# Whole transformer block in raw engine code: layernorm, rotary causal attention with split-bf16 scores, and a SiLU gate, scheduled from one shared step list

A Trainium2 kernel in raw Bass, reviewed for correctness before it was run.

## The reference

~~~python
import numpy as np
import jax
import jax.numpy as jnp
def _softmax(x, axis=-1):
    return jax.nn.softmax(x, axis=axis)
def _gelu(x):
    return jax.nn.gelu(x, approximate=True)
def _silu(x):
    return jax.nn.silu(x)
def _sigmoid(x):
    return jax.nn.sigmoid(x)
def _layernorm(x, axis=-1, eps=1e-05):
    m = jnp.mean(x, axis=axis, keepdims=True)
    v = jnp.var(x, axis=axis, keepdims=True)
    return (x - m) / jnp.sqrt(v + eps)
def _scatter_add(tgt, idx, src, axis=0):
    return tgt.at[idx].add(src)
def _segment_sum(src, seg, n):
    return jax.ops.segment_sum(src, seg, n)
kernel_name = 'mk_recurrent_d1_jaxref_r8_216fce'
def setup_inputs(seed: int=0):
    np.random.seed(seed)
    _w = jnp.asarray
    def _L0_attn_setup():
        import jax, jax.numpy as jnp
        import numpy as np
        B, T, C, H = (2, 256, 256, 16)
        HD = C // H
        BASE = 10000.0
        def _rope_tables(seq_len, d):
            p = jnp.arange(d // 2, dtype=jnp.float32)
            theta = jnp.power(BASE, -2.0 ** p / d)
            pos = jnp.arange(1, seq_len + 1, dtype=jnp.float32)[:, None]
            c = pos * theta
            ang = jnp.concatenate([c, c], axis=-1)
            return (jnp.cos(ang), jnp.sin(ang))
        def _rope(x):
            d = x.shape[-1]
            cos, sin = _rope_tables(x.shape[-2], d)
            half = d // 2
            x_rot = jnp.concatenate([-x[..., half:], x[..., :half]], axis=-1)
            return x * cos + x_rot * sin
        key = jax.random.key(seed)
        k1, k2, k3 = jax.random.split(key, 3)
        x = jax.random.normal(k1, (B, T, C), dtype=jnp.float32)
        Wqkv = jax.random.normal(k2, (3 * C, C), dtype=jnp.float32) * 0.02
        bqkv = jnp.zeros((3 * C,), dtype=jnp.float32)
        Wo = jax.random.normal(k3, (C, C), dtype=jnp.float32) * 0.02
        bo = jnp.zeros((C,), dtype=jnp.float32)
        return {'x': x, 'Wqkv': Wqkv, 'bqkv': bqkv, 'Wo': Wo, 'bo': bo}
    _L0_attn_in = _L0_attn_setup()
    def _L0_ffn_setup():
        import math
        import jax, jax.numpy as jnp
        import numpy as np
        DIM = 256
        RANK = 8
        B, T = (4, 512)
        def _orthogonal(key, n):
            a = jax.random.normal(key, (n, n), dtype=jnp.float32)
            q, r = jnp.linalg.qr(a)
            q = q * jnp.sign(jnp.diagonal(r))[None, :]
            return q
        key = jax.random.key(seed)
        kx, kf = jax.random.split(key)
        x = jax.random.normal(kx, (B, T, DIM), dtype=jnp.float32)
        fkeys = jax.random.split(kf, RANK)
        factors = jnp.stack([_orthogonal(fkeys[r], DIM) * (r + 1) ** (-0.5) for r in range(RANK)])
        bias = jnp.zeros((DIM,), dtype=jnp.float32)
        return {'x': x, 'factors': factors, 'bias': bias}
    _L0_ffn_in = _L0_ffn_setup()
    _d = {'L0_attn_x': _L0_attn_in['x'], 'L0_attn_Wqkv': _L0_attn_in['Wqkv'], 'L0_attn_bqkv': _L0_attn_in['bqkv'], 'L0_attn_Wo': _L0_attn_in['Wo'], 'L0_attn_bo': _L0_attn_in['bo'], 'L0_ffn_factors': _L0_ffn_in['factors'], 'L0_ffn_bias': _L0_ffn_in['bias']}
    _x0 = _d['L0_attn_x']
    _d['L0_attn_x'] = jax.random.normal(jax.random.fold_in(jax.random.key(seed), 1), (4, 512, 256), dtype=_x0.dtype)
    del _x0
    return _d
def reference(L0_attn_x, L0_attn_Wqkv, L0_attn_bqkv, L0_attn_Wo, L0_attn_bo, L0_ffn_factors, L0_ffn_bias):
    def _L0_attn_ref(x, Wqkv, bqkv, Wo, bo):
        import jax, jax.numpy as jnp
        import numpy as np
        B, T, C, H = (2, 256, 256, 16)
        HD = C // H
        BASE = 10000.0
        def _rope_tables(seq_len, d):
            p = jnp.arange(d // 2, dtype=jnp.float32)
            theta = jnp.power(BASE, -2.0 ** p / d)
            pos = jnp.arange(1, seq_len + 1, dtype=jnp.float32)[:, None]
            c = pos * theta
            ang = jnp.concatenate([c, c], axis=-1)
            return (jnp.cos(ang), jnp.sin(ang))
        def _rope(x):
            d = x.shape[-1]
            cos, sin = _rope_tables(x.shape[-2], d)
            half = d // 2
            x_rot = jnp.concatenate([-x[..., half:], x[..., :half]], axis=-1)
            return x * cos + x_rot * sin
        b, t, c = x.shape
        qkv = x @ Wqkv.T + bqkv
        q, k, v = jnp.split(qkv, 3, axis=-1)
        def to_heads(z):
            return z.reshape(b, t, H, HD).transpose(0, 2, 1, 3)
        q, k, v = (to_heads(q), to_heads(k), to_heads(v))
        q = _rope(q)
        k = _rope(k)
        scale = 1.0 / jnp.sqrt(jnp.float32(HD))
        att = jnp.einsum('bhqd,bhkd->bhqk', q, k) * scale
        causal = jnp.tril(jnp.ones((t, t), dtype=bool))
        att = jnp.where(causal, att, -jnp.inf)
        att = jax.nn.softmax(att, axis=-1)
        y = jnp.einsum('bhqk,bhkd->bhqd', att, v)
        y = y.transpose(0, 2, 1, 3).reshape(b, t, c)
        y = y @ Wo.T + bo
        return y
    def _L0_ffn_ref(x, factors, bias):
        import math
        import jax, jax.numpy as jnp
        import numpy as np
        DIM = 256
        RANK = 8
        B, T = (4, 512)
        def _orthogonal(key, n):
            a = jax.random.normal(key, (n, n), dtype=jnp.float32)
            q, r = jnp.linalg.qr(a)
            q = q * jnp.sign(jnp.diagonal(r))[None, :]
            return q
        rank = factors.shape[0]
        mixed = jnp.einsum('btd,rde->bte', x, factors)
        mixed = mixed / math.sqrt(rank) + bias
        return mixed
    x = L0_attn_x
    xn = _layernorm(x, axis=-1)
    s = _L0_attn_ref(xn, L0_attn_Wqkv, L0_attn_bqkv, L0_attn_Wo, L0_attn_bo)
    g = _silu(_L0_ffn_ref(xn, L0_ffn_factors, L0_ffn_bias))
    x = x + s * g
    return x
_drawn_inputs = setup_inputs
def setup_inputs(seed=0):
    import zlib
    import numpy as np
    out = dict(_drawn_inputs(seed))
    spreads = {'L0_attn_bqkv': (0.0, 0.754), 'L0_attn_bo': (0.0, 0.397), 'L0_ffn_bias': (0.0, 0.8)}
    factors = {'L0_attn_Wqkv': 8.0, 'L0_attn_Wo': 4.974}
    for name, (base, spread) in spreads.items():
        noise = np.random.default_rng([zlib.crc32(name.encode()), seed]).standard_normal(out[name].shape)
        drawn = base * np.exp(spread * noise) if base else spread * noise
        out[name] = jnp.asarray(drawn.astype(out[name].dtype))
    for name, factor in factors.items():
        out[name] = (out[name] * factor).astype(out[name].dtype)
    return out
~~~

## The kernel

A first version; none has passed the check yet.

The kernel computes x + attention(LN(x)) * silu(ffn(LN(x))) for four batches, with five hand-synchronised engine programs that all walk one static list of steps. Rotated q and k are each split into three bf16 parts, and six part products are stacked along the contraction, so that bf16 matmuls give near-fp32 scores. A first pass finds each row's maximum. Its negative enters the second score matmul as two extra contraction rows, and a ones column in v yields the softmax denominator. The next batches' projections and maxima and the previous batch's output are interleaved with the current batch's attention.

~~~python
from contextlib import ExitStack
import numpy as np
import concourse.bass as bass
from concourse import mybir
ALU = mybir.AluOpType
ACT = mybir.ActivationFunctionType
AX_X = mybir.AxisListType.X
F32 = mybir.dt.float32
BF16 = mybir.dt.bfloat16
P = 128
B, T, C = 4, 512, 256
H, HD = 16, 16
HALF = HD // 2
RANK = 8
QT = T // P
KC = C // P
GROUPS = H // 4
PAIRS = H // 2
EPS = 1e-5
MASKED = -1e30
Q_PARTS = (0, 0, 1, 1, 0, 2)
K_PARTS = (0, 1, 0, 1, 2, 0)
DOT_ROWS = len(Q_PARTS) * HD
SHIFT_ROWS = 2
ROWS = DOT_ROWS + SHIFT_ROWS
SCORE_BANKS = 3
EXP_BANKS = 2
WORK_BANKS = 2
X_SLOTS = 3
PROB_SLOTS = 4
MAX_CHUNKS = 11
EXP_CHUNKS = 5
def max_chunk(group, c):
    h = 4 * group
    if c < 4:
        return 3, [h + c]
    if c < 8:
        return 2, [h + c - 4]
    if c < 10:
        return 1, [h + 2 * (c - 8), h + 2 * (c - 8) + 1]
    return 0, [h, h + 1, h + 2, h + 3]
def exp_chunk(pair, c):
    h = 2 * pair
    if c < 2:
        return [(h + c, 0, 0)]
    if c < 4:
        return [(h + c - 2, 1, 0), (h + c - 2, 3, 3 * P)]
    return [(h, 2, 0), (h + 1, 2, 2 * P)]
def prob_place(head, key_tile):
    for c in range(EXP_CHUNKS):
        for h, j, col in exp_chunk(head // 2, c):
            if (h, j) == (head, key_tile):
                return c, col
def projection_steps(b):
    s = [("normalise", b, 0), ("turn_x", b, 0), ("turn_x", b, 1)]
    s += [("project_qk", b, 0), ("project_qk", b, 1), ("rotate", b, 0), ("high", b, 0),
          ("project_qk", b, 2), ("project_qk", b, 3), ("rest", b, 0), ("middle", b, 0),
          ("rotate", b, 1), ("high", b, 1), ("low", b, 0), ("rest", b, 1), ("middle", b, 1),
          ("low", b, 1)]
    return s
def value_steps(b):
    return [("project_vg", b, t) for t in range(QT)] + [("gate_exp", b, 0), ("gate", b, 0)]
def stack_steps(b):
    return [("stack", b, 0), ("stack", b, 1)]
def max_steps(b):
    return [("maxima", b, i) for i in range(GROUPS * MAX_CHUNKS)] + [("shift", b, 0)]
def attention_steps(b):
    s = []
    for pair in range(PAIRS):
        for c in range(EXP_CHUNKS):
            s.append(("scores", b, pair * EXP_CHUNKS + c))
            g = pair // 2 - 1
            if pair % 2 == 0 and g >= 0:
                if c == 1:
                    s.append(("values", b, g))
                if c == 3:
                    s.append(("take_o", b, g))
            if pair % 2 == 1 and g >= 0 and c == 0:
                s.append(("turn_o", b, g))
    g = GROUPS - 1
    return s + [("values", b, g), ("take_o", b, g), ("turn_o", b, g)]
def output_steps(b):
    return [("turn_y", b, 0), ("turn_y", b, 1), ("project_o", b, 0), ("project_o", b, 1)]
def merge(main, side, share):
    out, k = [], 0
    for i, step in enumerate(main):
        out.append(step)
        want = min(len(side), int(np.ceil(len(side) * (i + 1) / (len(main) * share))))
        out += side[k:want]
        k = max(k, want)
    return out + side[k:]
def plan():
    steps = [("load", 0, 0), ("load", 1, 0)] + projection_steps(0) + stack_steps(0)
    steps += value_steps(0) + projection_steps(1)
    steps += max_steps(0) + stack_steps(1)
    for b in range(B):
        side = output_steps(b - 1) if b else []
        if b + 1 < B:
            side += value_steps(b + 1)
        if b + 2 < B:
            side += [("load", b + 2, 0)] + projection_steps(b + 2)
        if b + 1 < B:
            side += max_steps(b + 1)
        steps += merge(attention_steps(b), side, 0.93)
        if b + 2 < B:
            steps += stack_steps(b + 2)
    return steps + output_steps(B - 1)
WORK_KINDS = ("turn_x", "project_qk", "project_vg", "shift", "turn_o", "turn_y", "project_o")
def block_kernel(nc, x, wqk, bqk, wv, wo, factors, bias_rows, cos, sin, out):
    steps = plan()
    seen, nth, work_order = {}, {}, []
    for step in steps:
        seen[step[0]] = seen.get(step[0], 0) + 1
        nth[step] = seen[step[0]]
        if step[0] in WORK_KINDS:
            work_order.append(step)
    work_use = {step: n for n, step in enumerate(work_order)}
    def count(kind, b, i=0):
        return nth[(kind, b, i)]
    with ExitStack() as ctx:
        def sb(name, shape, dt=F32):
            return ctx.enter_context(nc.sbuf_tensor(name, shape, dt))
        def bank(name):
            return ctx.enter_context(nc.psum_tensor(name, [P, 512], F32))
        def sem(name):
            return ctx.enter_context(nc.semaphore(name))
        ident = sb("ident", [P, P])
        ident_bf = sb("ident_bf", [P, P], BF16)
        later_k = sb("later_k", [P, P], BF16)
        later_q = sb("later_q", [P, P], BF16)
        cos_t = sb("cos_t", [P, T])
        sin_t = sb("sin_t", [P, T])
        wqk_sb = sb("wqk_sb", [P, KC, 4 * P])
        bqk_sb = sb("bqk_sb", [P, 4])
        wvg_sb = sb("wvg_sb", [P, KC, 2 * C])
        wo_sb = sb("wo_sb", [P, KC, C])
        bias_sb = sb("bias_sb", [P, 3 * C])
        xbuf = sb("xbuf", [P, X_SLOTS, QT, C])
        stats = sb("stats", [P, QT, 6])
        moments = sb("moments", [P, QT, 2])
        rstd = sb("rstd", [P, QT])
        minus_half = sb("minus_half", [P, QT])
        xn = sb("xn", [P, QT, C])
        xnT = sb("xnT", [P, KC, T])
        by_cos = sb("by_cos", [P, 2, T])
        by_sin = sb("by_sin", [P, 2, T])
        rotated = sb("rotated", [P, 2, 2, T])
        parts = sb("parts", [P, 2, 3, 2, T], BF16)
        qk = [[sb(f"stack_{n}{i}", [P, H, T], BF16) for n in "qk"] for i in range(2)]
        vaug = sb("vaug", [P, 2, QT, H, HD + 1])
        gate = sb("gate", [P, 2, QT, C])
        gate_e = sb("gate_e", [P, QT, C])
        rowmax = sb("rowmax", [P, QT, H])
        shift = sb("shift", [H, SHIFT_ROWS, T], BF16)
        probs = sb("probs", [P, PROB_SLOTS, EXP_CHUNKS, T])
        oT = sb("oT", [P, T])
        rden = sb("rden", [P, QT, 4])
        y = sb("y", [P, QT, C])
        yT = sb("yT", [P, KC, T])
        result = sb("result", [P, 2, 2, C])
        fac = probs[:, 0:2, :, :].rearrange("p a c t -> p (a c t)")[:, 0:KC * RANK * C].rearrange(
            "p (k r e) -> p k r e", k=KC, r=RANK)
        score_ps = [bank(f"score_ps{i}") for i in range(SCORE_BANKS)]
        exp_ps = [bank(f"exp_ps{i}") for i in range(EXP_BANKS)]
        o_ps = bank("o_ps")
        work_ps = [bank(f"work_ps{i}") for i in range(WORK_BANKS)]
        s_weights = sem("weights_loaded")
        s_vweights = sem("vg_weights_loaded")
        s_x = [sem(f"x_loaded{i}") for i in range(X_SLOTS)]
        s_consts = sem("constants_built")
        s_pool_own = sem("pool_own")
        s_dve_own = sem("dve_own")
        s_ones = sem("ones_set")
        s_factors = sem("factors_summed")
        done_pe = {k: sem(f"pe_{k}") for k in WORK_KINDS + ("maxima", "scores", "values")}
        taken = {k: sem(f"taken_{k}") for k in WORK_KINDS + ("maxima", "scores", "take_o")}
        s_moments = sem("moments_ready")
        s_xn = sem("xn_ready")
        s_rotated = sem("rotated_ready")
        s_high = sem("high_ready")
        s_rest = sem("rest_ready")
        s_middle = sem("middle_ready")
        s_low = sem("low_ready")
        s_stack = [[sem(f"stacked_{n}{i}") for n in "qk"] for i in range(2)]
        s_shift = [sem(f"shift_stacked{i}") for i in range(2)]
        s_gate_e = sem("gate_exp_ready")
        s_gate = sem("gate_ready")
        s_gated = sem("output_gated")
        s_result = sem("result_ready")
        s_out = [sem(f"out_stored{i}") for i in range(2)]
        x_v = x.rearrange("b (t p) c -> b p t c", p=P)
        out_v = out.rearrange("b (t p) c -> b p t c", p=P)
        def work(step):
            return work_ps[work_use[step] % WORK_BANKS]
        def wait_work_bank(pe, step):
            n = work_use[step] - WORK_BANKS
            if n >= 0:
                before = work_order[n]
                pe.wait_ge(taken[before[0]], nth[before])
        block = ctx.enter_context(nc.Block())
        @block.sync
        def _(sp):
            sp.dma_start(xbuf[:, 0], x_v[0]).then_inc(s_x[0], 16)
            sp.dma_start(wqk_sb[:], wqk.rearrange("(k p) n -> p k n", p=P)).then_inc(s_weights, 16)
            sp.dma_start(bqk_sb[:], bqk).then_inc(s_weights, 16)
            sp.dma_start(cos_t[:], cos).then_inc(s_weights, 16)
            sp.dma_start(sin_t[:], sin).then_inc(s_weights, 16)
            for k in range(KC):
                sp.dma_start(fac[:, k], factors[:, k * P:(k + 1) * P, :].rearrange("r p e -> p r e")
                             ).then_inc(s_vweights, 16)
            sp.dma_start(wvg_sb[:, :, 0:C], wv.rearrange("(k p) n -> p k n", p=P)).then_inc(s_vweights, 16)
            sp.dma_start(bias_sb[:], bias_rows).then_inc(s_vweights, 16)
            sp.dma_start(wo_sb[:], wo.rearrange("(k p) n -> p k n", p=P)).then_inc(s_vweights, 16)
            for kind, b, i in steps:
                if kind == "load" and b > 0:
                    if b >= X_SLOTS:
                        sp.wait_ge(s_result, count("project_o", b - X_SLOTS, 1))
                    sp.dma_start(xbuf[:, b % X_SLOTS], x_v[b]).then_inc(s_x[b % X_SLOTS], 16)
                elif kind == "stack":
                    sp.wait_ge(s_low, count("low", b, i))
                    sp.wait_ge(s_middle, count("middle", b, i))
                    if b >= 2:
                        sp.wait_ge(done_pe["scores"], (b - 1) * PAIRS * EXP_CHUNKS)
                    for g, part in enumerate((Q_PARTS, K_PARTS)[i]):
                        for half in range(2):
                            row = g * HD + half * HALF
                            sp.dma_start(qk[b % 2][i][row:row + HALF, :, :],
                                         parts[:, i, part, half, :]).then_inc(s_stack[b % 2][i], 16)
                elif kind == "shift":
                    sp.wait_ge(taken["shift"], count("shift", b))
                    for r in range(SHIFT_ROWS):
                        sp.dma_start(qk[b % 2][0][DOT_ROWS + r:DOT_ROWS + r + 1, :, :],
                                     shift[:, r, :]).then_inc(s_shift[b % 2], 16)
                elif kind == "project_o":
                    n = count(kind, b, i)
                    sp.wait_ge(s_result, n)
                    sp.dma_start(out_v[b, :, 2 * i:2 * i + 2, :], result[:, i]).then_inc(s_out[i], 16)
            for i in range(2):
                sp.wait_ge(s_out[i], 16 * B)
        @block.tensor
        def _(pe):
            for step in steps:
                kind, b, i = step
                if kind in WORK_KINDS:
                    wait_work_bank(pe, step)
                    ps = work(step)
                if kind == "turn_x":
                    if b == 0 and i == 0:
                        pe.wait_ge(s_consts, 4)
                    pe.wait_ge(s_xn, count("normalise", b))
                    for t in range(QT):
                        mm = pe.transpose(ps[:, t * P:(t + 1) * P], xn[:, t, i * P:(i + 1) * P], ident[:])
                    mm.then_inc(done_pe[kind], 1)
                elif kind == "project_qk":
                    if b == 0 and i == 0:
                        pe.wait_ge(s_weights, 64)
                    pe.wait_ge(taken["turn_x"], count("turn_x", b, KC - 1))
                    for k in range(KC):
                        mm = pe.matmul(ps[:, :], wqk_sb[:, k, i * P:(i + 1) * P], xnT[:, k, :],
                                       start=(k == 0), stop=(k == KC - 1))
                    mm.then_inc(done_pe[kind], 1)
                elif kind == "project_vg":
                    if b == 0 and i == 0:
                        pe.wait_ge(s_vweights, 80)
                        pe.wait_ge(s_factors, 1)
                    for k in range(KC):
                        mm = pe.matmul(ps[:, :], xnT[:, k, i * P:(i + 1) * P], wvg_sb[:, k, :],
                                       start=(k == 0), stop=(k == KC - 1))
                    mm.then_inc(done_pe[kind], 1)
                elif kind == "maxima":
                    n = count(kind, b, i)
                    if n > SCORE_BANKS:
                        pe.wait_ge(taken[kind], n - SCORE_BANKS)
                    if i == 0:
                        for s in range(2):
                            pe.wait_ge(s_stack[b % 2][s], 16 * 12 * (b // 2 + 1))
                    sps = score_ps[(n - 1) % SCORE_BANKS]
                    tile, heads = max_chunk(i // MAX_CHUNKS, i % MAX_CHUNKS)
                    width = (tile + 1) * P
                    for s, h in enumerate(heads):
                        pe.matmul(sps[:, s * width:(s + 1) * width],
                                  qk[b % 2][0][0:DOT_ROWS, h, tile * P:(tile + 1) * P],
                                  qk[b % 2][1][0:DOT_ROWS, h, 0:width], start=(s == 0), stop=False)
                    diagonal = sps[:, 0:len(heads) * width].rearrange("p (h k) -> p h k", k=width)[:, :, tile * P:]
                    mm = pe.matmul(diagonal, ident_bf[:], later_k[:].unsqueeze(1).broadcast_to([P, len(heads), P]), start=False, stop=True)
                    mm.then_inc(done_pe[kind], 1)
                elif kind == "shift":
                    pe.wait_ge(taken["maxima"], count("maxima", b, GROUPS * MAX_CHUNKS - 1))
                    for t in range(QT):
                        mm = pe.transpose(ps[0:H, t * P:(t + 1) * P], rowmax[:, t, :], ident[:])
                    mm.then_inc(done_pe[kind], 1)
                elif kind == "scores":
                    n = count(kind, b, i)
                    if n > EXP_BANKS:
                        pe.wait_ge(taken[kind], n - EXP_BANKS)
                    if i == 0:
                        pe.wait_ge(s_shift[b % 2], 16 * SHIFT_ROWS * (b // 2 + 1))
                        if b == 0:
                            pe.wait_ge(s_ones, 3)
                    eps = exp_ps[(n - 1) % EXP_BANKS]
                    blocks = exp_chunk(i // EXP_CHUNKS, i % EXP_CHUNKS)
                    for n, (h, j, col) in enumerate(blocks):
                        pe.matmul(eps[:, col:col + T - j * P],
                                  qk[b % 2][1][0:ROWS, h, j * P:(j + 1) * P],
                                  qk[b % 2][0][0:ROWS, h, j * P:T], start=(n == 0), stop=False)
                    if len(blocks) == 1:
                        diagonal = eps[:, 0:P]
                    else:
                        step_c = blocks[1][2] // P
                        diagonal = eps[:, :].rearrange("p (n q) -> p n q", q=P)[:, 0:step_c + 1:step_c, :]
                    mm = pe.matmul(diagonal, ident_bf[:], later_q[:].unsqueeze(1).broadcast_to([P, len(blocks), P]), start=False, stop=True)
                    mm.then_inc(done_pe[kind], 1)
                elif kind == "values":
                    pe.wait_ge(taken["scores"], (b * PAIRS + 2 * i + 2) * EXP_CHUNKS)
                    n = count(kind, b, i)
                    if n > 1:
                        pe.wait_ge(taken["take_o"], n - 1)
                    if i == 0:
                        pe.wait_ge(taken["project_vg"], count("project_vg", b, QT - 1))
                    for j in range(QT):
                        for s in range(4):
                            h = 4 * i + s
                            c, col = prob_place(h, j)
                            slot = (b * PAIRS + h // 2) % PROB_SLOTS
                            mm = pe.matmul(o_ps[32 * s:32 * s + HD + 1, j * P:T], vaug[:, b % 2, j, h, :],
                                           probs[:, slot, c, col:col + T - j * P],
                                           start=(j == 0), stop=(j == QT - 1))
                    mm.then_inc(done_pe[kind], 1)
                elif kind == "turn_o":
                    pe.wait_ge(taken["take_o"], count("take_o", b, i))
                    for t in range(QT):
                        mm = pe.transpose(ps[:, t * P:(t + 1) * P], oT[:, t * P:(t + 1) * P], ident[:])
                    mm.then_inc(done_pe[kind], 1)
                elif kind == "turn_y":
                    pe.wait_ge(taken["turn_o"], count("turn_o", b, GROUPS - 1))
                    for t in range(QT):
                        mm = pe.transpose(ps[:, t * P:(t + 1) * P], y[:, t, i * P:(i + 1) * P], ident[:])
                    mm.then_inc(done_pe[kind], 1)
                elif kind == "project_o":
                    pe.wait_ge(taken["turn_y"], count("turn_y", b, KC - 1))
                    for s in range(2):
                        t = 2 * i + s
                        for k in range(KC):
                            mm = pe.matmul(ps[:, s * C:(s + 1) * C], yT[:, k, t * P:(t + 1) * P], wo_sb[:, k, :],
                                           start=(k == 0), stop=(k == KC - 1))
                    mm.then_inc(done_pe[kind], 1)
        @block.vector
        def _(dve):
            own = [0]
            def after(instruction):
                own[0] += 1
                instruction.then_inc(s_dve_own, 1)
                dve.wait_ge(s_dve_own, own[0])
            def sum_factors():
                dve.wait_ge(s_vweights, 80)
                for k in range(KC):
                    f = dve.tensor_reduce(wvg_sb[:, k, C:2 * C], fac[:, k].rearrange("p r e -> p e r"),
                                          AX_X, ALU.add)
                f.then_inc(s_factors, 1)
            for step in steps:
                kind, b, i = step
                if kind in WORK_KINDS:
                    ps = work(step)
                if kind == "normalise":
                    dve.wait_ge(s_x[b % X_SLOTS], 16 * (b // X_SLOTS + 1))
                    if b > 0:
                        dve.wait_ge(s_xn, count("normalise", b - 1))
                    for t in range(QT):
                        last = dve.bn_stats(stats[:, t, :], xbuf[:, b % X_SLOTS, t, :])
                    after(last)
                    for t in range(QT):
                        last = dve.bn_aggr(moments[:, t, :], stats[:, t, :])
                    last.then_inc(s_moments, 1)
                    if b == 0:
                        for n in range(2):
                            dve.memset(qk[n][1][DOT_ROWS:ROWS, :, :], 1.0).then_inc(s_ones, 1)
                        dve.memset(vaug[:, :, :, :, HD:HD + 1], 1.0)
                        dve.memset(o_ps[:, :], 0.0).then_inc(s_ones, 1)
                elif kind == "project_qk":
                    n = count(kind, b, i)
                    dve.wait_ge(done_pe[kind], n)
                    if n > 2 and i % 2 == 0:
                        dve.wait_ge(s_rotated, (n - 1) // 2)
                    if b == 0 and i == 0:
                        dve.wait_ge(s_weights, 64)
                    dve.scalar_tensor_tensor(out=by_cos[:, i % 2, :], in0=ps[:, :], scalar=bqk_sb[:, i:i + 1],
                                             in1=cos_t[:], op0=ALU.add, op1=ALU.mult)
                    dve.scalar_tensor_tensor(out=by_sin[:, i % 2, :], in0=ps[:, :], scalar=bqk_sb[:, i:i + 1],
                                             in1=sin_t[:], op0=ALU.add, op1=ALU.mult
                                             ).then_inc(taken[kind], 1)
                elif kind == "project_vg":
                    dve.wait_ge(done_pe[kind], count(kind, b, i))
                    if b >= 2 and i == 0:
                        dve.wait_ge(done_pe["values"], (b - 1) * GROUPS)
                        dve.wait_ge(s_result, count("project_o", b - 2, 1))
                    dve.tensor_tensor(vaug[:, b % 2, i, :, 0:HD],
                                      ps[:, 0:C].rearrange("p (h d) -> p h d", h=H),
                                      bias_sb[:, 0:C].rearrange("p (h d) -> p h d", h=H), ALU.add)
                    dve.scalar_tensor_tensor(out=gate[:, b % 2, i, :], in0=ps[:, C:2 * C],
                                             scalar=float(RANK) ** -0.5, in1=bias_sb[:, C:2 * C],
                                             op0=ALU.mult, op1=ALU.add).then_inc(taken[kind], 1)
                elif kind == "maxima":
                    dve.wait_ge(done_pe[kind], count(kind, b, i))
                    if b > 0 and i == 0:
                        dve.wait_ge(done_pe["shift"], count("shift", b - 1))
                    sps = score_ps[(count(kind, b, i) - 1) % SCORE_BANKS]
                    tile, heads = max_chunk(i // MAX_CHUNKS, i % MAX_CHUNKS)
                    width = (tile + 1) * P
                    dve.tensor_reduce(rowmax[:, tile, heads[0]:heads[0] + len(heads)],
                                      sps[:, 0:len(heads) * width].rearrange("p (h k) -> p h k", k=width),
                                      AX_X, ALU.max).then_inc(taken[kind], 1)
                elif kind == "shift":
                    dve.wait_ge(done_pe[kind], count(kind, b))
                    if b > 0:
                        dve.wait_ge(s_shift[(b - 1) % 2], 16 * SHIFT_ROWS * ((b - 1) // 2 + 1))
                    after(dve.tensor_scalar(shift[:, 0, :], ps[0:H, :], -1.0, None, ALU.mult))
                    dve.scalar_tensor_tensor(out=shift[:, 1, :], in0=ps[0:H, :], scalar=-1.0,
                                             in1=shift[:, 0, :], op0=ALU.mult, op1=ALU.subtract
                                             ).then_inc(taken[kind], 1)
                elif kind == "turn_o":
                    n = count(kind, b, i)
                    dve.wait_ge(done_pe[kind], n)
                    if i == 0 and b > 0:
                        dve.wait_ge(done_pe["turn_y"], count("turn_y", b - 1, KC - 1))
                    o = ps[:, :].rearrange("p (t h d) -> p t h d", t=QT, h=4)
                    after(dve.reciprocal(rden[:], o[:, :, :, HD]))
                    dve.tensor_tensor(y[:, :, 4 * HD * i:4 * HD * (i + 1)].rearrange("p t (h d) -> p t h d", h=4),
                                      o[:, :, :, 0:HD],
                                      rden[:].unsqueeze(3).broadcast_to([P, QT, 4, HD]), ALU.mult
                                      ).then_inc(taken[kind], 1)
                    if n < B * GROUPS:
                        dve.wait_ge(taken[kind], n)
                elif kind == "project_o":
                    dve.wait_ge(done_pe[kind], count(kind, b, i))
                    if b > 0:
                        dve.wait_ge(s_out[i], 16 * b)
                    for s in range(2):
                        r = dve.tensor_tensor(result[:, i, s, :], ps[:, s * C:(s + 1) * C], bias_sb[:, 2 * C:],
                                              ALU.add)
                    r.then_inc(taken[kind], 1)
                if step == ("project_qk", 0, 3):
                    sum_factors()
        @block.scalar
        def _(act):
            for step in steps:
                kind, b, i = step
                if kind in WORK_KINDS:
                    ps = work(step)
                if kind == "turn_x":
                    act.wait_ge(done_pe[kind], count(kind, b, i))
                    if b > 0 and i == 0:
                        act.wait_ge(done_pe["project_qk"], count("project_qk", b - 1, 3))
                        act.wait_ge(done_pe["project_vg"], count("project_vg", b - 1, QT - 1))
                    act.activation(xnT[:, i, :], ps[:, :], ACT.Copy).then_inc(taken[kind], 1)
                elif kind == "high":
                    n = count(kind, b, i)
                    act.wait_ge(s_rotated, n)
                    if b > 0:
                        act.wait_ge(s_stack[(b - 1) % 2][i], 16 * 12 * ((b - 1) // 2 + 1))
                    act.activation(parts[:, i, 0], rotated[:, i], ACT.Copy).then_inc(s_high, 1)
                elif kind == "middle":
                    act.wait_ge(s_rest, count(kind, b, i))
                    act.activation(parts[:, i, 1], rotated[:, i], ACT.Copy).then_inc(s_middle, 1)
                elif kind == "gate_exp":
                    act.wait_ge(taken["project_vg"], count("project_vg", b, QT - 1))
                    if b > 0:
                        act.wait_ge(s_gate, b)
                    act.activation(gate_e[:], gate[:, b % 2], ACT.Tanh, scale=0.5).then_inc(s_gate_e, 1)
                elif kind == "scores":
                    n = count(kind, b, i)
                    act.wait_ge(done_pe[kind], n)
                    pair = b * PAIRS + i // EXP_CHUNKS
                    if b == 0 and i == 0:
                        act.wait_ge(s_factors, 1)
                    if pair >= PROB_SLOTS and i % EXP_CHUNKS == 0:
                        act.wait_ge(done_pe["values"], (pair - PROB_SLOTS) // 2 + 1)
                    act.activation(probs[:, pair % PROB_SLOTS, i % EXP_CHUNKS, :],
                                   exp_ps[(n - 1) % EXP_BANKS][:, :], ACT.Exp, scale=float(HD) ** -0.5
                                   ).then_inc(taken[kind], 1)
                elif kind == "take_o":
                    n = count(kind, b, i)
                    act.wait_ge(done_pe["values"], n)
                    if n > 1:
                        act.wait_ge(done_pe["turn_o"], n - 1)
                    act.activation(oT[:], o_ps[:, :], ACT.Copy).then_inc(taken[kind], 1)
                elif kind == "turn_y":
                    act.wait_ge(done_pe[kind], count(kind, b, i))
                    if b > 0 and i == 0:
                        act.wait_ge(done_pe["project_o"], count("project_o", b - 1, 1))
                    act.activation(yT[:, i, :], ps[:, :], ACT.Copy).then_inc(taken[kind], 1)
        @block.gpsimd
        def _(pool):
            own = [0]
            def after(instruction):
                own[0] += 1
                instruction.then_inc(s_pool_own, 1)
                pool.wait_ge(s_pool_own, own[0])
            after(pool.memset(ident[:], 0.0))
            pool.affine_select(out=ident[:], in_=ident[:], compare_op=ALU.not_equal, fill=1.0, base=0,
                               pattern=[[-1, P]], channel_multiplier=1).then_inc(s_consts, 1)
            pool.wait_ge(s_consts, 1)
            pool.tensor_copy(ident_bf[:], ident[:]).then_inc(s_consts, 1)
            pool.memset(later_k[:], 0.0)
            after(pool.memset(later_q[:], 0.0))
            pool.affine_select(out=later_k[:], in_=later_k[:], compare_op=ALU.is_ge, fill=MASKED, base=0,
                               pattern=[[-1, P]], channel_multiplier=1).then_inc(s_consts, 1)
            pool.affine_select(out=later_q[:], in_=later_q[:], compare_op=ALU.is_ge, fill=MASKED, base=0,
                               pattern=[[1, P]], channel_multiplier=-1).then_inc(s_consts, 1)
            after(pool.memset(minus_half[:], -0.5))
            for kind, b, i in steps:
                if kind == "normalise":
                    pool.wait_ge(s_moments, b + 1)
                    if b > 0:
                        pool.wait_ge(done_pe["turn_x"], count("turn_x", b - 1, KC - 1))
                    after(pool.tensor_scalar(rstd[:], moments[:, :, 1], EPS, None, ALU.add))
                    after(pool.tensor_tensor(rstd[:], rstd[:], minus_half[:], ALU.pow))
                    for t in range(QT):
                        last = pool.tensor_scalar(xn[:, t, :], xbuf[:, b % X_SLOTS, t, :], moments[:, t, 0:1],
                                                  rstd[:, t:t + 1], ALU.subtract, ALU.mult)
                    last.then_inc(s_xn, 1)
                elif kind == "rotate":
                    n = count(kind, b, i)
                    pool.wait_ge(taken["project_qk"], count("project_qk", b, 2 * i + 1))
                    if b > 0:
                        pool.wait_ge(s_low, count("low", b - 1, i))
                        pool.wait_ge(s_middle, count("middle", b - 1, i))
                    pool.tensor_tensor(rotated[:, i, 0, :], by_cos[:, 0, :], by_sin[:, 1, :], ALU.subtract)
                    pool.tensor_tensor(rotated[:, i, 1, :], by_cos[:, 1, :], by_sin[:, 0, :], ALU.add
                                       ).then_inc(s_rotated, 1)
                elif kind == "rest":
                    pool.wait_ge(s_high, count("high", b, i))
                    pool.tensor_tensor(rotated[:, i], rotated[:, i], parts[:, i, 0], ALU.subtract
                                       ).then_inc(s_rest, 1)
                elif kind == "low":
                    pool.wait_ge(s_middle, count("middle", b, i))
                    pool.tensor_tensor(parts[:, i, 2], rotated[:, i], parts[:, i, 1], ALU.subtract
                                       ).then_inc(s_low, 1)
                elif kind == "gate":
                    pool.wait_ge(s_gate_e, b + 1)
                    after(pool.tensor_scalar(gate_e[:], gate_e[:], 0.5, 0.5, ALU.mult, ALU.add))
                    pool.tensor_tensor(gate[:, b % 2], gate[:, b % 2], gate_e[:], ALU.mult
                                       ).then_inc(s_gate, 1)
                elif kind == "project_o":
                    n = count(kind, b, i)
                    pool.wait_ge(taken[kind], n)
                    pool.wait_ge(s_gate, b + 1)
                    pool.tensor_tensor(result[:, i], result[:, i], gate[:, b % 2, 2 * i:2 * i + 2, :],
                                       ALU.mult).then_inc(s_gated, 1)
                    pool.wait_ge(s_gated, n)
                    pool.tensor_tensor(result[:, i], result[:, i], xbuf[:, b % X_SLOTS, 2 * i:2 * i + 2, :],
                                       ALU.add).then_inc(s_result, 1)
def rope_tables():
    p = np.arange(HALF, dtype=np.float32)
    theta = np.power(np.float32(10000.0), -np.float32(2.0) ** p / np.float32(HD)).astype(np.float32)
    pos = np.arange(1, T + 1, dtype=np.float32)
    angle = (np.repeat(theta, H)[:, None] * pos[None, :]).astype(np.float32)
    return np.cos(angle.astype(np.float64)).astype(np.float32), np.sin(angle.astype(np.float64)).astype(np.float32)
def kernel(L0_attn_x, L0_attn_Wqkv, L0_attn_bqkv, L0_attn_Wo, L0_attn_bo, L0_ffn_factors, L0_ffn_bias):
    import concourse.bacc as bacc
    from concourse.bass_utils import run_bass_kernel_spmd as run
    w = np.ascontiguousarray(L0_attn_Wqkv)
    bqkv = np.ascontiguousarray(L0_attn_bqkv)
    order = np.arange(2 * C).reshape(2, H, 2, HALF).transpose(0, 2, 3, 1).reshape(-1)
    cos, sin = rope_tables()
    arrays = {
        "x": np.ascontiguousarray(L0_attn_x),
        "wqk": np.ascontiguousarray(w[order].T),
        "bqk": np.ascontiguousarray(bqkv[order].reshape(4, P).T),
        "wv": np.ascontiguousarray(w[2 * C:].T),
        "wo": np.ascontiguousarray(np.asarray(L0_attn_Wo).T),
        "factors": np.ascontiguousarray(L0_ffn_factors),
        "bias_rows": np.ascontiguousarray(np.broadcast_to(
            np.concatenate([bqkv[2 * C:], np.asarray(L0_ffn_bias), np.asarray(L0_attn_bo)]), (P, 3 * C))),
        "cos": cos,
        "sin": sin,
    }
    nc = bacc.Bacc("TRN2", target_bir_lowering=False, num_devices=1)
    args = [nc.dram_tensor(n, a.shape, mybir.dt.from_np(a.dtype), kind="ExternalInput").ap()
            for n, a in arrays.items()]
    out = nc.dram_tensor("out", (B, T, C), F32, kind="ExternalOutput").ap()
    block_kernel(nc, *args, out)
    return run(nc, [arrays], core_ids=[0]).results[0]["out"]
~~~

## The check

The check is the build for the chip, then a run in the instruction-level simulator with its race detector on. The run must end, and the outputs must be finite and agree with the reference within bounds. The ways it can end:

A. it passes
B. a data race: two accesses to the same memory (SBUF, PSUM or DRAM) that nothing orders, a PSUM bank conflict among them
C. a semaphore race: a wait that different increments can meet, or an increment or clear that is not ordered with a wait and can change what the wait sees
D. deadlock or hang: instructions wait on each other for ever, whether the build finds the cycle, the simulator stops, or the run times out
E. NaN or inf turns up in an output or on the way
F. wrong values: finite, but they differ from the reference by more than the check allows
G. a read of memory that was never written or still holds another tile's data, or an access out of bounds
H. the build refuses the kernel: no space, an operand or instruction that the hardware rules do not allow, or a check of the builder such as low-precision accumulation
I. the chip stops the program with an error

## The review, before the run

**Deadlock.** Every engine walks the same `steps`, so it is enough that each wait names an earlier step.
- `stack(b)` waits for `(b - 1) * PAIRS * EXP_CHUNKS` scores. It is emitted after attention(b-2), which brings the count there.
- `project_vg(b>=2)` waits for project_o(b-2), which comes earlier in the same side list.
- `turn_o(b,0)` waits for turn_y(b-1,1). In the sparsest merge (b=3, four side steps) turn_y 1 lands after main index 12 and turn_o is index 18.
- `load(3)` waits for `s_result` 2, after output_steps(0).

No wait points forward.

**Semaphore counts.**
- `s_weights` takes 4 DMAs (64) and `s_vweights` takes 5 (80).
- `s_stack` takes 12 DMAs, 192 per batch, against `16 * 12 * (b // 2 + 1)`.
- `s_shift` gains 32 per batch, and `s_out` 16 per batch with 64 at the end.

Waits on DMA semaphores ask for full totals. The next batch to use such a semaphore is issued only after those waits have passed. Compute semaphores each have one incrementing engine.

**Buffer reuse.**
- `parts`: `high` waits for the previous stack DMAs; `middle` and `low` follow it.
- `rotated`: guarded by `s_low` and `s_middle`. `by_cos`/`by_sin`: by `s_rotated` at (n-1)//2.
- `xnT`: guarded by done project_qk and project_vg of b-1.
- `probs`: pair p waits for values (p-4)//2+1, the group that read the slot. The `fac` alias uses 4096 of 5120 floats and is released by `s_factors`.
- `vaug`, `gate`, `rowmax`, `shift`, `oT`, `y`, `yT`, `result` and `xbuf` each have a covering wait.
- Same-engine read-after-write on VectorE and GpSimd goes through `after`, `s_consts`, `s_gated`, `s_gate`, or a round trip through another engine.

**PSUM.** Eight banks are used (3+2+1+2). In maxima and scores only the first matmul has `start`. Later blocks find clear bits and overwrite, then the mask matmul accumulates over written columns. In `values`, four groups share `o_ps`, each starting in its own 32-partition quadrant. The Trainium skill's PSUM page makes the cleared region bank by written quadrants, so they do not disturb one another. Rows 17–31 of each quadrant are zeroed by `dve.memset(o_ps[:, :], 0.0)`, so the full copy to `oT` reads no NaN. Work banks wait for the consumer two uses back.

**Layouts.** `order` gives partition d*16+h, matching `np.repeat(theta, H)` and the flat order of the [8,16,512] stack destination. Exp chunks fill exactly 512 columns (512; 384+128; 256+256). Diagonals fall at column blocks 0; 0 and 3; 0 and 2. Transposed `o` splits as 4×32 with the denominator at column 16.

**Numerics.** Six products leave roughly fp32 error. The two-part shift is common to numerator and denominator, so its rounding cancels. Masked scores of -1e30 become exp 0 with no infinity. SiLU as x(0.5 tanh(x/2)+0.5) is exact algebra. The theta expression has the reference's precedence.

**Space.** The SBUF tensors sum to 212,208 bytes per partition. The skill's SBUF page leaves about 208 KiB, in practice about 212,800, so the slack is about 600 bytes. It is tight but fits with small padding.

**Least trusted.** Operand forms that the builder might refuse deserve the least trust:
- the stack and shift DMAs, whose two sides differ in shape ([8,16,512] from [128,512]), though element counts and partition dims are sound;
- the single-block diagonal, [128,128] out against a [128,1,128] moving operand;
- the fp32 `values` matmul with output at partition 96, a start the skill's TensorE page lists as legal;
- `ALU.pow` on GpSimd.

None is shown to be illegal, and no ordering fault was found.

A 0.64, B 0.05, C 0.02, D 0.03, E 0.01, F 0.07, G 0.02, H 0.15, I 0.01

Forecast: A

## The result

The version passed the check.

## Why

Only one result is shown, a pass, with no earlier try and no run with a part left out. The run therefore settles that the whole holds. Which line carries which part is read from the code, and every slip below is not run.

**Shared score banks.** A two-block chunk puts two blocks in one bank and then adds the mask to both diagonals. `start=(n == 0)` lets only the first block clear the written-bits. The second block finds clear bits and overwrites, and the mask, with `start=False`, adds to both. With `start=True` on each block, the second would clear the first block's bits. On a chip the mask would then replace the first diagonal, giving scores of 0 or -1e30 and finite wrong values (not run).

**`o_ps`.** Four heads accumulate at `32 * s`, one per quadrant, each with its own `start=(j == 0)`. The j = 0 matmul writes all 512 columns, so the narrower later ones always have a partial sum beneath them. Each head fills 17 of its 32 rows, while `take_o` copies all 128 partitions. `dve.memset(o_ps[:, :], 0.0)` fills the rest, and PE's wait on `s_ones` at 3 puts that memset before the first `values`. Without the memset, the copy would read PSUM that was never written (not run).

**`probs`.** There are four slots and two pairs to a group. Pair 4 reuses pair 0's slot and waits for values count (4-4)//2+1 = 1, group 0 of batch 0. Pair 8, the first of batch 1, waits for 3, which is group 2 and holds pairs 4 and 5. The wait is a second cover: `take_o` of group 0 comes before pair 4 in ScalarE's own order and has already waited for values count 1, so without the `+ 1` the slot would still be covered in this step order (not run). The factors borrow slots 0 and 1, 4096 of 5120 floats, and ScalarE waits for `s_factors` before its first exponential.

**Stack buffers.** Each batch adds 12 DMAs, 192 counts, to each of its two semaphores. PE waits for the full total, `16 * 12 * (b // 2 + 1)`. Before overwriting, `pe`'s reads of the same parity are covered by SP's wait for `(b - 1) * PAIRS * EXP_CHUNKS` scores, which is all scores through batch b-2. The shift DMAs come later in SP's own order and write rows 96 and 97. The maxima read only `0:DOT_ROWS`, so the two do not overlap.

**No cycle.** All engines walk one list, and the waits traced name earlier steps. The closest is batch 3, with 52 main steps and four side steps. `turn_y` 1 follows main index 12, and `turn_o` for group 0 is index 18. A side list placed after that `turn_o` would make VectorE wait in `turn_o` for a `turn_y` whose work bank PE could be holding back (not run).

**Numbers.** Weight order d*16+h matches `np.repeat(theta, H)` and the [8, 16, 512] destination. Diagonals land at blocks 0, then 0 and 3, then 0 and 2, matching `step_c`. The bf16 rounding of the shift is the same in numerator and denominator.

**Space and operand forms.** The tensors sum to 212,208 bytes per partition, and the build found room. It also took the unequal-shape DMAs, the [128, 1, 128] moving operand and `ALU.pow` on GpSimd.

The evidence does not show the error margin against the bound, nor how near the build came to its space limit.

## On a chip

The stack DMAs copy 128 source partitions into an [8, 16, 512] destination, and a skill page's DMA rule says that an SBUF-side pattern which steps partitions in a later dimension is mis-addressed on trn2. As printed, neither side does so, but how the lowering matches the two shapes is not shown. Speed and chip numerics (the Exp and Tanh tables, and `ALU.pow` on GpSimd) are also left open, since nothing from a chip is shown.

## The review in hindsight

The forecast was right. The deciding step was treating the kernel as five walks of one list and then counting the tightest meeting of main and side steps: "turn_y 1 lands after main index 12 and turn_o is index 18". The semaphore totals (192 per batch for the stacks, 64 and 80 for the weights) and the written-bit argument for the shared banks closed the other large risks.

The review gave H 0.15 and listed four operand forms as least trusted. It showed none to be illegal, and for one, the output at partition 96, it cited a page that allows the start. The build took them all.

There is one real thinness. "`vaug`, `gate`, `rowmax`, `shift`, `oT`, `y`, `yT`, `result` and `xbuf` each have a covering wait" names nine buffers and quotes none of the waits. The lines exist, for example `dve.wait_ge(s_out[i], 16 * b)` for `result` and `dve.wait_ge(done_pe["shift"], count("shift", b - 1))` for `rowmax`. A reader could not have confirmed the claim from the review alone.

## What to carry to other kernels

When several hand-synchronised engines follow one static step list, check that every wait names an earlier step, and count positions where two merged lists meet. When several matmul groups share a PSUM bank, list which matmul clears the written-bits, over which quadrants, and whether a later adding matmul still finds its bits set. If a full-width copy reads partitions that the matmuls never write, find the line that fills them. For rotating slots, put real numbers into the release formula at the first reuse and at the first reuse across a batch.
